# A change to a kernel

A Trainium2 kernel in raw Bass. Each change is traced through the code before it is run; then its result is given, and at the end why.

## The inputs

From the reference program:

~~~python
kernel_name = 'mk_gnn_preln_d2_gnn_r32_10fe89'
~~~

The reference program's inputs, by name, type and shape:

~~~text
x: float32 [50000, 128]
src: int32 [50000]
dst: int32 [50000]
edge_attr_64: float32 [50000, 64]
L0_gnn_Wq: float32 [128, 128]
L0_gnn_bq: float32 [128]
L0_gnn_Wk: float32 [128, 128]
L0_gnn_bk: float32 [128]
L0_gnn_Wv: float32 [128, 128]
L0_gnn_bv: float32 [128]
L0_gnn_Wskip: float32 [128, 128]
L0_gnn_bskip: float32 [128]
L1_gnn_W_kernel: float32 [128, 256]
L1_gnn_W_bias: float32 [256]
L1_gnn_We_kernel: float32 [64, 128]
L1_gnn_We_bias: float32 [128]
~~~

## The kernel

This version passes the check below. Parts that the changes do not touch are left out, as marked.

~~~python
from contextlib import ExitStack
import numpy as np
import concourse.bass as bass
from concourse import mybir
from concourse.alu_op_type import AluOpType as ALU
F32 = mybir.dt.float32
BF16 = mybir.dt.bfloat16
I32 = mybir.dt.int32
ACT = mybir.ActivationFunctionType
AX_X = mybir.AxisListType.X
N, D, E, HEADS, DE = 50000, 128, 50000, 4, 64
CH = D // HEADS
NODES = 100
TILES = N // NODES
WIN = 128
B = 10
BATCHES = TILES // B
PAIRS = B // 2
BH = B * HEADS
FIRST = PAIRS - 1
EPS = 1e-5
BIG = 3.0e38
SCALE = 1.0 / float(np.sqrt(CH))
ROWS = 125
EROWS = E // ROWS
# ... lines 26 to 35 stand in the diff
T_PE = (2, 2)
C_DVE = (STAT_STEPS + 16, STAT_STEPS + 4)
C_ACT = (4, 2)
C_PE = (5, 2)
NEVER = 2.0 * TILES
class Batch:
    def __init__(self, off, i=None):
        self.off, self.i = off, i
    def plus(self, n):
        return Batch(self.off + n, self.i)
    @property
    def par(self):
        return self.off % 2
    @property
    def known(self):
        return self.i is None
    def count(self, per, n):
        return self.off * per + n if self.known else self.i * (2 * per) + (self.off * per + n)
    def half(self, per, n):
        return (self.off // 2) * per + n if self.known else self.i * per + ((self.off // 2) * per + n)
def wait(eng, sem, value):
    if isinstance(value, int) and value <= 0:
        return
    eng.wait_ge(sem, value)
def pairs_ahead(k, j):
    return k.plus(j // PAIRS), j % PAIRS
def exists(k):
    return not k.known or 0 <= k.off < BATCHES
def steps(eng, body, first, last):
    inner = first + 3
    rounds = (last - 4 - inner) // 2
    for n in range(first, inner):
        body(Batch(n))
    with eng.Fori(0, rounds) as i:
        for n in (inner, inner + 1):
            body(Batch(n, i))
    for n in range(inner + 2 * rounds, last + 1):
        body(Batch(n))
def build(nc, x, edges, ea, Wq, bq, Wk, bk, Wv, bv, Ws, bs, W1, b1, We, be, out):
    x1 = nc.dram_tensor("x1_rows", (N, D), F32, kind="Internal").ap()
    starts_dram = nc.dram_tensor("window_starts", (2 * TG, ROWS), I32, kind="Internal").ap()
    with ExitStack() as ctx:
        def sb(name, shape, dt=F32):
            return ctx.enter_context(nc.sbuf_tensor("sb_" + name, shape, dt))
# ... lines 80 to 85 left out
        n0tab = sb("n0tab", [B, BATCHES])
# ... lines 87 to 166 left out
        hT = sb("hT", [128, PAIRS, 2, 2, 128])
        qkv = sb("qkv", [128, 2, B, 3 * D])
        prod = sb("prod", [128, 2, D])
        alpha = sb("alpha", [128, 2, 128])
        fmax = sb("fmax", [BH, WIN])
        smax = sb("smax", [BH, WIN])
        dl = sb("dl", [128, BH])
        vw = sb("vw", [128, 2, B, D + 4])
# ... lines 175 to 185 stand in the diff
        ps_dv, ps_misc, ps_agg, ps_mT = banks[4], banks[5], banks[6], banks[7]
        ps_pair = [ps_agg, ps_mT]
        ps_t1, ps_self, ps_msg = banks[0:2], banks[2:4], [banks[4], banks[6]]
        const_load = sem("const_load")
        const_made = sem("const_made")
        bias_step = sem("bias_step")
        bias_placed = sem("bias_placed")
        search = sem("search")
# ... lines 194 to 204 left out
        class Layer:
            def __init__(self, n):
                def s(name):
                    return sem(f"L{n}_{name}")
# ... lines 209 to 226 left out
                self.hT_sb = s("h_turned_copied")
                self.mT = s("member_turned")
                self.mT_sb = s("member_turned_copied")
                self.qkv = s("qkv_ready")
                self.qkv_sb = s("qkv_copied")
                self.dv = s("skip_and_qe_ready")
                self.tile = s("tile_step")
                self.aT = s("alpha_turned")
                self.maxT = s("max_turned")
                self.mid = s("mid_step")
# ... lines 237 to 242 stand in the diff
                    return sem(f"L{n}_long_{name}")
                self.n = n
                self.rows = s("rows_loaded")
                self.edges = s("edges_loaded")
                self.feat = s("features_loaded")
                self.gathered = s("gathered")
                self.stored = s("stored")
                self.go = s("waits_over")
                self.dve_tile, self.act_tile, self.pe_tile = s("dve_tile"), s("act_tile"), s("pe_tile")
                self.dve, self.act, self.pe = s("dve_chunk"), s("act_chunk"), s("pe_chunk")
                self.first = {
                    "SP": [],
                    "Pool": [],
                    "DVE": [(self.dve_tile, T_DVE[n]), (self.dve, C_DVE[n])],
# ... lines 257 to 259 left out
        L0, L1 = Layer(0), Layer(1)
# ... lines 261 to 263 left out
        def long_tiles(eng, L, S, before, chunk, after):
            for p in range(2):
                eng.wait_ge(L.stored[p], 16 * (BATCHES // 2))
# ... lines 267 to 272 left out
            for primed, by in S.first[eng.engine.name]:
                eng.sem_inc(primed, by)
            with eng.If(count > 0):
                with eng.Fori(1, count + 1) as i:
                    tile = eng.value_load(next_long[0:1, bass.ds(eng.snap(cursor), 1)], min_val=0, max_val=TILES - 1)
                    first = eng.value_load(first_chunk[0:1, bass.ds(tile, 1)], min_val=0, max_val=EROWS - 1)
# ... lines 279 to 281 left out
                    with eng.Fori(first, end) as c:
# ... lines 283 to 289 left out
        def _(sp):
# ... lines 291 to 317 left out
            def batch_starts(k):
                _, found = nc.values_load_multi_w_load_instructions(
                    starts[0:1, bass.ds(k.count(B, 0), B)], engines=(sp.engine,), min_val=0, max_val=E - WIN,
                    skip_runtime_bounds_check_because="counts of edges, held to E - WIN where they were made")
                return found
            def windows(k):
                p = k.par
                wait(sp, L0.idx, k.plus(-2).count(N_IDX, 2))
# ... lines 326 to 330 left out
            def features(k):
                p = k.par
                wait(sp, L1.agg, k.plus(-2).count(B, B))
                sp.wait_ge(starts_in, 16)
                for t, start in enumerate(batch_starts(k)):
                    sp.dma_start(eaw[:, p, t, 0:DE], ea[bass.ds(start, WIN), :]).then_inc(L1.ea[p], 16)
            def nodes(L, k, table, part):
                p = k.par
                first, last = ((0, 2 * FIRST), (2 * FIRST, B))[part]
                wait(sp, L.tile, k.plus(-2).count(N_TILE, 3 * last // 2))
                rows = table[bass.ds(k.count(B * NODES, first * NODES), (last - first) * NODES), :]
                sp.dma_start(xn[:, p, first:last, :], rows.rearrange("(t n) d -> n t d", n=NODES)
                             ).then_inc(L.xn[part][p], 16)
            def store(L, k, table, done_sem, per):
                p = k.par
                sp.wait_ge(done_sem, k.count(per, per))
                rows = table[bass.ds(k.count(B * NODES, 0), B * NODES), :]
                sp.dma_start(rows.rearrange("(t n) d -> n t d", n=NODES), xo[:, p, :, :]).then_inc(L.stored[p], 16)
# ... lines 349 to 361 stand in the diff
                nodes(L0, Batch(0), x, part)
            windows(Batch(1))
# ... lines 364 to 370 stand in the diff
                    sp.sem_inc(S.go, 1)
                    sp.dma_start(xn[:, 0, 0, :], table[bass.ds(tile * NODES, NODES), :]).then_inc(S.rows, 16)
                return before
            def long_edges(S):
                def chunk(c, tile, n):
                    sp.wait_ge(S.dve, n * C_DVE[S.n])
                    sp.sem_inc(S.go, 1)
                    sp.dma_start(chunk_e[:], edges[bass.ds(c * ROWS, ROWS), :]).then_inc(S.edges, 16)
                    if S is S1:
                        sp.dma_start(eaw[0:ROWS, 0, 0, 0:DE], ea[bass.ds(c * ROWS, ROWS), :]).then_inc(S.feat, 16)
                return chunk
            def long_store(S, to):
                def after(i, tile, n):
                    sp.wait_ge(S.dve_tile, i * T_DVE[S.n] + T_DVE[S.n])
                    sp.sem_inc(S.go, 1)
                    sp.dma_start(to[bass.ds(tile * NODES, NODES), :], xo[:, 0, 0, :]).then_inc(S.stored, 16)
# ... lines 387 to 389 left out
            long_tiles(sp, L0, S0, long_rows(L0, S0, x), long_edges(S0), long_store(S0, x1))
            sp.sem_inc(long_done[0], 1)
            sp.wait_ge(long_done[0], 1)
            for part in (0, 1):
                nodes(L1, Batch(0), x1, part)
            nodes(L1, Batch(1), x1, 0)
            features(Batch(0))
            steps(sp, lambda k: step(L1, x1, out, L1.tile, N_OUT, k), 0, BATCHES)
            long_tiles(sp, L1, S1, long_rows(L1, S1, x1), long_edges(S1), long_store(S1, out))
        @block.gpsimd
        def _(pool):
# ... lines 401 to 405 left out
            pool.iota(n0tab[:], pattern=[[B * NODES, BATCHES]], base=0, channel_multiplier=NODES,
# ... lines 407 to 424 left out
                                        ).then_inc(rows_gather, 16)
            def gathers(L, k, table):
                p = k.par
                pool.wait_ge(L.cols, k.count(1, 1))
                for t in range(B):
                    if t % 2 == 0:
                        wait(pool, L.relu, k.plus(-2).count(2 * B, 2 * t + 4))
                        pool.sem_inc(L.pair_free, 1)
# ... lines 433 to 438 stand in the diff
                    pool.wait_ge(S.act, n * C_ACT[S.n])
                    pool.sem_inc(S.go, 1)
                    pool.indirect_dma_start(out=xs[0:ROWS, 0, 0, :], out_offset=None, in_=table,
                                            in_offset=bass.IndirectOffsetOnAxis(ap=chunk_e[:, 0:1], axis=0)
# ... lines 443 to 448 stand in the diff
            long_tiles(pool, L1, S1, None, long_gather(S1, x1), None)
        @block.vector
        def _(dve):
            dve.memset(next_e[:], E).then_inc(list_step, 1)
            dve.memset(weaug[:], 0.0).then_inc(zeroed, 1)
            dve.memset(bsplit[:], 0.0).then_inc(zeroed, 1)
            dve.memset(ones_b[:], 1.0).then_inc(zeroed, 1)
            dve.memset(w1m[:], 0.0).then_inc(zeroed, 1)
# ... lines 457 to 468 left out
            for g in range(TG):
                ins = dve.tensor_scalar(cmp1[:, g, :], ps_misc[0:ROWS, 0:EROWS], thr[:, g:g + 1], None, ALU.is_lt)
            ins.then_inc(search, 1)
            dve.wait_ge(search, 2)
            dve.tensor_reduce(cnt1[:], cmp1[:], AX_X, ALU.add).then_inc(search, 1)
            dve.wait_ge(search, 3)
            dve.tensor_scalar(row_f[:], cnt1[:], -1.0, 0.0, ALU.add, ALU.max)
            dve.tensor_scalar(row_i[:], cnt1[:], -1.0, 0.0, ALU.add, ALU.max).then_inc(search, 1)
            dve.wait_ge(rows_gather, 16 * TG)
            for g in range(TG):
                ins = dve.tensor_scalar(cmp2[:, g, :], row_e[:, g, 1::2], thr[:, g:g + 1], None, ALU.is_lt)
            ins.then_inc(search, 1)
            dve.wait_ge(search, 5)
            dve.tensor_reduce(cnt2[:], cmp2[:], AX_X, ALU.add).then_inc(search, 1)
            dve.wait_ge(search, 6)
            dve.scalar_tensor_tensor(lo_f[:], row_f[:], float(ROWS), cnt2[:], ALU.mult, ALU.add).then_inc(search, 1)
# ... lines 485 to 508 left out
            dve.tensor_tensor(bmsg[:, 0:D], brow[:, 5, :], berow[:], ALU.add).then_inc(bias_step, 1)
            dve.memset(bmsg[:, D:D + 1], 1.0).then_inc(bias_step, 1)
            dve.tensor_copy(w1m[:, 0:D], w1[:, D:2 * D]).then_inc(bias_step, 1)
            def list_long_tiles():
# ... lines 513 to 516 left out
                dve.tensor_scalar(chunk_lo[:], lo, 1.0 / ROWS, -1.0, ALU.mult, ALU.add)
                dve.tensor_scalar(chunk_hi[:], hi, 1.0 / ROWS, 2.0, ALU.mult, ALU.add)
# ... lines 519 to 521 left out
                dve.tensor_scalar(unsorted[:, 1:2], unsorted[:, 0:1], -1.0, 1.0, ALU.mult, ALU.add)
                dve.tensor_scalar(unsorted[:, 2:3], unsorted[:, 0:1], float(EROWS), None, ALU.mult)
# ... lines 524 to 526 left out
                dve.tensor_scalar(first_chunk[:], chunk_lo[:], 0.0, unsorted[:, 1:2], ALU.max, ALU.mult)
                dve.tensor_scalar(end_chunk[:], chunk_hi[:], unsorted[:, 2:3], float(EROWS), ALU.max, ALU.min
                                  ).then_inc(list_step, 1)
                dve.tensor_reduce(long_count_f[:], is_long, AX_X, ALU.add).then_inc(list_step, 1)
                dve.tensor_scalar(later, is_long, -NEVER, NEVER, ALU.mult, ALU.add).then_inc(list_step, 1)
                dve.wait_ge(list_step, 8)
                dve.tensor_copy(long_count[:], long_count_f[:]).then_inc(list_step, 1)
                dve.tensor_tensor(later, later, tile_no[:], ALU.add).then_inc(list_step, 1)
                dve.wait_ge(list_step, 10)
                dve.tensor_tensor_scan(later_min[:, ::-1], zeros[:, ::-1], later[:, ::-1], 2 * NEVER,
                                       ALU.add, ALU.min).then_inc(list_step, 1)
                dve.wait_ge(list_step, 11)
                dve.tensor_scalar(next_long[:], later_min[:], float(TILES - 1), None, ALU.min).then_inc(list_step, 1)
            def idx_rows(k):
                p = k.par
# ... lines 542 to 553 left out
            def gather_cols(L, k):
                dve.wait_ge(L0.idx, k.count(N_IDX, 3))
                wait(dve, L.gat[k.par], k.half(16 * B, 0))
                dve.tensor_scalar(src_idx[:, k.par, :], src_all[:, bass.ds(k.count(B, 0), B)], 0, None, ALU.add
                                  ).then_inc(L.cols, 1)
            def segment_mask(k):
                p = k.par
                dve.wait_ge(L0.spread, k.count(1, 1))
                wait(dve, L0.seg, k.plus(-1).count(N_SEG, N_SEG))
                dve.tensor_copy(drep[:], ps_misc[0:BH, 0:WIN]).then_inc(L0.seg, 1)
                dve.wait_ge(L0.seg, k.count(N_SEG, 1))
                dve.tensor_tensor(dne[:], drep[:, 1:WIN], drep[:, 0:WIN - 1], ALU.not_equal).then_inc(L0.seg, 1)
                dve.wait_ge(L0.seg, k.count(N_SEG, 2))
                dve.tensor_scalar(segm[:, p, 1:WIN], dne[:], -BIG, None, ALU.mult).then_inc(L0.seg, 1)
            def members(L, k, first, last, used):
                p, tiles = k.par, last - first
                dve.wait_ge(L0.idx, k.count(N_IDX, 4))
                wait(dve, L.agg, used)
                dve.tensor_tensor(member[:, p, first:last, :],
                                  drel_all[:, bass.ds(k.count(B, first), tiles)].unsqueeze(2)
                                  .to_broadcast([128, tiles, NODES]),
                                  iota[:].unsqueeze(1).to_broadcast([128, tiles, NODES]), ALU.is_equal
                                  ).then_inc(L.member, 1)
            def source_stats(L, k, first=0, last=B):
                p = k.par
                if first == 0:
                    dve.wait_ge(L.gat[p], k.half(16 * B, 16 * B))
                    wait(dve, L.stat, k.plus(-2).count(N_STAT, 1))
                for t in range(first, last):
                    ins = dve.bn_stats(st[:, p, B + t, :], xs[:, p, t, :])
                if last == B:
                    ins.then_inc(L.bn, 1)
            def node_stats(L, k, part):
                p = k.par
                first, last = ((0, 2 * FIRST), (2 * FIRST, B))[part]
                dve.wait_ge(L.xn[part][p], k.half(16, 16))
                if part == 0:
                    wait(dve, L.stat, k.plus(-2).count(N_STAT, 1))
                for t in range(first, last):
                    ins = dve.bn_stats(st[0:NODES, p, t, :], xn[:, p, t, :])
                if part == 1:
                    ins.then_inc(L.bn, 1)
            def stat_math(n, p, c):
                if n == 0:
                    dve.tensor_tensor(ssum[:, c], st[:, p, c, 1], st[:, p, c, 4], ALU.add)
                    dve.tensor_tensor(sdif[:, c], st[:, p, c, 1], st[:, p, c, 4], ALU.subtract)
                    return dve.tensor_tensor(svar[:, c], st[:, p, c, 2], st[:, p, c, 5], ALU.add)
                if n == 1:
                    dve.scalar_tensor_tensor(sd2[:, c], sdif[:, c], 0.25, sdif[:, c], ALU.mult, ALU.mult)
                    return dve.tensor_scalar(sv2[:, c], svar[:, c], 1.0 / D, EPS, ALU.mult, ALU.add)
                if n == 2:
                    return dve.tensor_tensor(var[:, c], sd2[:, c], sv2[:, c], ALU.add)
                if n == 3:
                    return dve.tensor_scalar(guess[:, 0, c], var[:, c].bitcast(I32), -0.5, RSQRT_BITS,
                                             ALU.mult, ALU.add)
                if n == N_STAT:
                    return dve.scalar_tensor_tensor(shift[:, p, c], ssum[:, c], -0.5, rstd[:, p, c],
                                                    ALU.mult, ALU.mult)
                m = (n - 4) // 3
                y = guess[:, m % 2, c].bitcast(F32)
                if (n - 4) % 3 == 0:
                    return dve.tensor_tensor(nwt[:, 0, c], y, y, ALU.mult)
                if (n - 4) % 3 == 1:
                    return dve.scalar_tensor_tensor(nwt[:, 1, c], nwt[:, 0, c], -0.5, var[:, c], ALU.mult, ALU.mult)
                better = guess[:, (m + 1) % 2, c].bitcast(F32) if m < NEWTON - 1 else rstd[:, p, c]
                return dve.scalar_tensor_tensor(better, nwt[:, 1, c], 1.5, y, ALU.add, ALU.mult)
            def stat_step(L, k, n):
# ... lines 621 to 623 left out
                else:
                    dve.wait_ge(L.stat, k.count(N_STAT, n))
                if n == N_STAT - 1:
                    wait(dve, L.relu, k.plus(-2).count(2 * B, 2 * B))
                stat_math(n, k.par, slice(0, 2 * B)).then_inc(L.shift if n == N_STAT else L.stat, 1)
            def all_stats(L, k):
                source_stats(L, k)
                node_stats(L, k, 0)
                node_stats(L, k, 1)
                for n in range(N_STAT + 1):
                    stat_step(L, k, n)
            def segment_max(k):
                p = k.par
                dve.wait_ge(L0.aT, k.count(1, 1))
                wait(dve, L0.maxT, k.plus(-1).count(1, 1))
                dve.tensor_tensor_scan(fmax[:], segm[:, p, 0:WIN], ps_misc[0:BH, 0:WIN], -BIG, ALU.add, ALU.max
                                       ).then_inc(L0.mid, 1)
                dve.wait_ge(L0.mid, k.count(N_MID, 1))
                dve.tensor_tensor_scan(smax[:, ::-1], segm[:, p, 1:WIN + 1][:, ::-1], fmax[:, ::-1], -BIG,
                                       ALU.add, ALU.max).then_inc(L0.mid, 1)
            def below_max(k):
                p = k.par
# ... lines 646 to 648 left out
            def weigh(k):
                p = k.par
                dve.wait_ge(L0.exp, k.count(1, 1))
                wait(dve, L0.agg, k.plus(-2).count(PAIRS, PAIRS))
                split = dict(h=HEADS)
                dve.tensor_tensor(vw[:, p, :, 0:D].rearrange("e t (h c) -> e t h c", **split),
                                  qkv[:, p, :, 2 * D:3 * D].rearrange("e t (h c) -> e t h c", **split),
                                  vw[:, p, :, D:D + HEADS].unsqueeze(3).to_broadcast([128, B, HEADS, CH]),
                                  ALU.mult).then_inc(L0.mid, 1)
            def pair_scores(k, j):
                p = k.par
                dve.wait_ge(L0.dv, k.count(PAIRS, j + 1))
                dve.wait_ge(L0.qkv_sb, k.count(B, 2 * j + 2))
                wait(dve, L0.tile, k.count(N_TILE, 3 * j))
                t2 = slice(2 * j, 2 * j + 2)
# ... lines 664 to 670 stand in the diff
                dve.wait_ge(L0.tile, k.count(N_TILE, 3 * j + 1))
                if j == 0:
                    wait(dve, L0.mid, k.plus(-2).count(N_MID, 3))
                dve.tensor_reduce(alpha[:, p, 2 * HEADS * j:2 * HEADS * (j + 1)],
                                  prod[:].rearrange("e t (h c) -> e (t h) c", h=HEADS), AX_X, ALU.add
                                  ).then_inc(L0.tile, 1)
            def out_step(k, j, n):
                p = k.par
                t2 = slice(2 * j, 2 * j + 2)
# ... lines 680 to 706 stand in the diff
                def stats(*numbers):
                    for n in numbers:
                        if nxt:
                            stat_step(L0, k.plus(1), n)
# ... lines 711 to 716 stand in the diff
                if nxt:
                    node_stats(L0, k.plus(1), 1)
                stats(0)
                if prev:
                    below_max(k.plus(-1))
                stats(1)
                if this:
                    pair_scores(k, 0)
                stats(2, 3, 4, 5)
                if prev:
                    weigh(k.plus(-1))
                stats(6, 7, 8, 9)
                if this:
                    pair_scores(k, 1)
                stats(10, 11, 12, 13)
                outs(0)
                if nxt:
                    segment_mask(k.plus(1))
                if nxt3:
                    idx_rows(k.plus(3))
                outs(1, 2)
                if this:
                    pair_scores(k, 2)
                if nxt:
                    members(L0, k.plus(1), 0, 6, k.plus(-1).count(PAIRS, 3))
                if nxt3:
                    idx_cols(k.plus(3))
                    gather_cols(L0, k.plus(3))
                outs(3, 4)
                if this:
                    pair_scores(k, 3)
# ... lines 748 to 754 stand in the diff
                gather_cols(L0, Batch(n))
            segment_mask(Batch(0))
            idx_rows(Batch(2))
            idx_cols(Batch(2))
            list_long_tiles()
            members(L0, Batch(0), 0, 6, 0)
# ... lines 761 to 767 stand in the diff
                t2 = slice(2 * j, 2 * j + 2)
                a = ps_self[q][0:NODES, 0:2 * D].rearrange("n (t c) -> n t c", t=2)
                m = ps_msg[q][0:NODES, 0:2 * (D + 4)].rearrange("n (t c) -> n t c", t=2)
                if n == 0:
                    dve.wait_ge(L1.qkv, k.count(B, 2 * j + 2))
                    wait(dve, L1.tile, k.count(N_OUT, 3 * j))
                    dve.tensor_tensor(yself[:], xn[:, p, t2, :], a, ALU.add).then_inc(L1.tile, 1)
                elif n == 1:
                    dve.tensor_scalar(deg[:], m[:, :, D:D + 1], 1.0, None, ALU.max).then_inc(L1.tile, 1)
                else:
# ... lines 778 to 780 left out
                    for t in range(2):
                        ins = dve.scalar_tensor_tensor(xo[:, p, 2 * j + t, :], m[:, t, 0:D], deg[:, t, :],
                                                       yself[:, t, :], ALU.mult, ALU.add)
                    ins.then_inc(L1.tile, 1)
            def step1(k):
                nxt, nxt2, nxt3 = (exists(k.plus(n)) for n in (1, 2, 3))
                def sums(j, first):
                    for n in range(3):
                        sum_step(k, j, n)
                        if nxt and first is not None:
                            stat_step(L1, k.plus(1), first + n)
# ... lines 792 to 809 left out
                if nxt2:
                    source_stats(L1, k.plus(2), 0, 5)
                sums(4, None)
                if nxt2:
                    source_stats(L1, k.plus(2), 5, B)
            def long_node_stats(S):
                def before(i, tile, n):
                    base = i * T_DVE[S.n]
                    dve.wait_ge(S.rows, i * 16)
                    dve.bn_stats(st[0:NODES, 0, 0, :], xn[:, 0, 0, :]).then_inc(S.dve_tile, 1)
                    for m in range(STAT_STEPS):
                        dve.wait_ge(S.dve_tile, base + (1 + m))
                        stat_math(m, 0, slice(0, 1)).then_inc(S.dve_tile, 1)
                    dve.memset(acc[:], 0.0).then_inc(S.dve_tile, 1)
                    dve.memset(run_max[:], -BIG).then_inc(S.dve_tile, 1)
                    dve.wait_ge(S.pe_tile, i * T_PE[S.n] + 2)
                    if S is S0:
                        ins = dve.tensor_tensor(xsk[:, 0, 0, :], xn[:, 0, 0, :], ps_dv[0:NODES, 0:D], ALU.add)
                    else:
                        ins = dve.tensor_tensor(yself[:, 0, :], xn[:, 0, 0, :], ps_self[0][0:NODES, 0:D], ALU.add)
                    ins.then_inc(S.dve_tile, 1)
# ... lines 831 to 839 left out
            def long_source_stats(S, n, first):
                base = n * C_DVE[S.n] + first
# ... lines 842 to 846 left out
            def long_chunk0(c, tile, n):
# ... lines 848 to 850 left out
                dve.tensor_scalar(outside[:], member[0:ROWS, 0, 0, :], -1.0, BIG, ALU.add, ALU.mult).then_inc(S.dve, 1)
                long_source_stats(S, n, 3)
                dve.wait_ge(S.act, n * C_ACT[0] + 3)
                dve.tensor_tensor(prod[0:ROWS, 0, :], ps_dv[0:ROWS, 0:D], qkv[0:ROWS, 0, 0, D:2 * D], ALU.mult
                                  ).then_inc(S.dve, 1)
                dve.wait_ge(S.dve, base + 1)
                dve.tensor_reduce(alpha[0:ROWS, 0, 0:HEADS], prod[0:ROWS, 0, :].rearrange("e (h c) -> e h c", h=HEADS),
                                  AX_X, ALU.add).then_inc(S.dve, 1)
                dve.wait_ge(S.dve, base + 2)
                for h in range(HEADS):
                    ins = dve.scalar_tensor_tensor(masked[:, h, :], member[0:ROWS, 0, 0, :], alpha[0:ROWS, 0, h:h + 1],
                                                   outside[:], ALU.mult, ALU.add)
                ins.then_inc(S.dve, 1)
# ... lines 864 to 878 left out
                dve.tensor_tensor(vw[0:ROWS, 0, 0, 0:D].rearrange("e (h c) -> e h c", h=HEADS),
                                  qkv[0:ROWS, 0, 0, 2 * D:3 * D].rearrange("e (h c) -> e h c", h=HEADS),
                                  vw[0:ROWS, 0, 0, D:D + HEADS].unsqueeze(2).to_broadcast([ROWS, HEADS, CH]),
                                  ALU.mult).then_inc(S.dve, 1)
                dve.tensor_tensor(acc[:, 0:D].rearrange("n (h c) -> n h c", h=HEADS),
                                  acc[:, 0:D].rearrange("n (h c) -> n h c", h=HEADS),
                                  rescale[:].unsqueeze(2).to_broadcast([NODES, HEADS, CH]), ALU.mult)
                dve.tensor_tensor(acc[:, D:D + HEADS], acc[:, D:D + HEADS], rescale[:], ALU.mult).then_inc(S.dve, 1)
                dve.wait_ge(S.dve, base + 11)
                dve.wait_ge(S.pe, n * C_PE[0] + 5)
                dve.tensor_tensor(acc[:], acc[:], ps_agg[0:NODES, 0:D + HEADS], ALU.add).then_inc(S.dve, 1)
            def long_finish0(i, tile, n):
                S, base = S0, i * T_DVE[0] + (STAT_STEPS + 4)
                dve.wait_ge(S.dve, n * C_DVE[0])
                dve.tensor_scalar(den[:, 0, 0, :], acc[:, D:D + HEADS], 1e-16, None, ALU.add).then_inc(S.dve_tile, 1)
# ... lines 894 to 905 stand in the diff
                dve.wait_ge(S1.pe, n * C_PE[1] + 2)
                dve.tensor_tensor(acc[:], acc[:], ps_msg[0][0:NODES, 0:D + HEADS], ALU.add).then_inc(S1.dve, 1)
            def long_finish1(i, tile, n):
                dve.wait_ge(S1.dve, n * C_DVE[1])
                dve.tensor_scalar(deg[:, 0, :], acc[:, D:D + 1], 1.0, None, ALU.max).then_inc(S1.dve_tile, 1)
                dve.wait_ge(S1.dve_tile, i * T_DVE[1] + (STAT_STEPS + 5))
                dve.scalar_tensor_tensor(xo[:, 0, 0, :], acc[:, 0:D], deg[:, 0, :], yself[:, 0, :],
                                         ALU.mult, ALU.add).then_inc(S1.dve_tile, 1)
# ... lines 914 to 920 left out
            source_stats(L1, Batch(1))
            steps(dve, step1, 0, BATCHES - 1)
            long_tiles(dve, L1, S1, long_node_stats(S1), long_chunk1, long_finish1)
        @block.scalar
        def _(act):
            def relu_tile(L, k, j, t, freed_sem, freed):
                p, q, n = k.par, (k.par * PAIRS + j) % 2, 2 * j + t
# ... lines 928 to 939 left out
            def copy_hT(k, j):
                q = (k.par * PAIRS + j) % 2
                act.wait_ge(L0.hT, k.count(PAIRS, j + 1))
                wait(act, L0.dv, k.plus(-1).count(PAIRS, j + 1))
                src = ps_hT[q][:, :].rearrange("c (t s n) -> c t s n", t=2, s=2)
                nc.scalar.copy(hT[:, j, :, 0, 0:NODES], src[:, :, 0, 0:NODES])
                nc.scalar.copy(hT[:, j, :, 1, :], src[:, :, 1, :]).then_inc(L0.hT_sb, 1)
            def copy_qkv(k, j):
                p = k.par
                for t in range(2 * j, 2 * j + 2):
                    act.wait_ge(L0.qkv, k.count(B, t + 1))
                    if t == 0:
                        wait(act, L0.mid, k.plus(-2).count(N_MID, 4))
                    nc.scalar.copy(qkv[:, p, t, :], ps_qkv[t % 2][:, 0:3 * D]).then_inc(L0.qkv_sb, 1)
            def copy_memberT(k, g):
                t, n = 4 * g, min(4, B - 4 * g)
                act.wait_ge(L0.mT, k.count(3, g + 1))
                if g == 0:
                    wait(act, L0.dv, k.plus(-2).count(PAIRS, PAIRS))
                nc.scalar.copy(memberT[:, k.par, t:t + n, :],
                               ps_mT[0:NODES, 0:n * WIN].rearrange("n (t e) -> n t e", e=WIN)).then_inc(L0.mT_sb, 1)
            def exps(k):
                p = k.par
                act.wait_ge(L0.mid, k.count(N_MID, 3))
                wait(act, L0.agg, k.plus(-2).count(PAIRS, PAIRS))
                nc.scalar.activation(vw[:, p, :, D:D + HEADS], dl[:].rearrange("e (t h) -> e t h", h=HEADS),
                                     ACT.Exp, scale=SCALE).then_inc(L0.exp, 1)
            def step0(k):
                this, prev = exists(k), exists(k.plus(-1))
                for j in range(PAIRS):
                    ahead, a = pairs_ahead(k, j + 1)
                    if exists(ahead) and (this or a >= 1):
# ... lines 972 to 975 left out
                    if exists(ahead) and (this or a >= 2):
                        relu_pair(L0, ahead, a, L0.hT, ahead.count(PAIRS, a - 1))
# ... lines 978 to 989 left out
            steps(act, step0, 0, BATCHES)
            def copy_agg(k, t):
                act.wait_ge(L1.agg, k.count(B, t + 1))
                wait(act, L1.qkv, k.count(B, t - 1))
                nc.scalar.copy(aggT[:, t % 2, :, :],
                               ps_t1[t % 2][:, 0:3 * NODES].rearrange("c (s n) -> c s n", s=3)
                               ).then_inc(L1.hT_sb, 1)
            def step1(k):
                for j in range(PAIRS):
                    for t in range(2):
                        ahead, a = pairs_ahead(k, j + 2)
                        if exists(ahead):
                            relu_tile(L1, ahead, a, t, L1.agg, ahead.count(B, 2 * a - 3 + t))
                        ahead, a = pairs_ahead(k, j + 1)
                        if exists(ahead):
                            copy_agg(ahead, 2 * a + t)
            def long_turned_rows(S):
                def before(i, tile, n):
                    act.wait_ge(S.dve_tile, i * T_DVE[S.n] + (1 + STAT_STEPS))
# ... lines 1009 to 1012 left out
                    if S is S0:
# ... lines 1014 to 1042 left out
            steps(act, step1, 0, BATCHES - 1)
            long_tiles(act, L1, S1, long_turned_rows(S1), long_chunk1, None)
        @block.tensor
        def _(pe):
# ... lines 1047 to 1060 left out
            def turn_idx(k):
                p = k.par
                pe.wait_ge(L0.idx, k.count(N_IDX, 2))
                if k.known and k.off < 3:
                    wait(pe, L0.idx, k.plus(-1).count(N_IDX, N_IDX))
                wait(pe, L0.seg, k.plus(-2).count(N_SEG, 1))
# ... lines 1067 to 1070 left out
            def spread_rows(k):
                wait(pe, L0.mid, k.plus(-2).count(N_MID, 3))
                if k.known and k.off < 2:
                    pe.wait_ge(L0.idx, k.plus(1).count(N_IDX, N_IDX))
                nc.tensor.matmul(ps_misc[0:BH, 0:WIN], rep[:], rows_f[:, k.par, 1, :], start=True, stop=True
                                 ).then_inc(L0.spread, 1)
            def turn_members(k, g):
                p, t = k.par, 4 * g
                if g < 2:
                    pe.wait_ge(L0.member, k.count(2, g + 1))
                wait(pe, L0.mT_sb, k.count(3, g))
                if g == 0:
                    wait(pe, L0.fin, k.plus(-2).count(N_FIN, fin_count(3, 2)))
                for n in range(min(4, B - t)):
                    last = nc.tensor.transpose(ps_mT[0:NODES, n * WIN:(n + 1) * WIN], member[:, p, t + n, :], ident[:])
                last.then_inc(L0.mT, 1)
            def turn_h(k, j):
                q = (k.par * PAIRS + j) % 2
                pe.wait_ge(L0.relu, k.count(2 * B, 4 * j + 4))
                wait(pe, L0.hT_sb, k.count(PAIRS, j - 1))
                out4 = ps_hT[q][:, :].rearrange("c (t s n) -> c t s n", t=2, s=2)
                for t in range(2):
                    nc.tensor.transpose(out4[:, t, 0, 0:NODES], hn[:, q, t, :], ident[0:NODES, 0:NODES])
                    last = nc.tensor.transpose(out4[:, t, 1, :], hs[:, q, t, :], ident[:])
                last.then_inc(L0.hT, 1)
            def project(k, j):
                pe.wait_ge(L0.hT_sb, k.count(PAIRS, j + 1))
                for t in range(2):
                    n = 2 * j + t
                    wait(pe, L0.qkv_sb, k.count(B, n - 1))
                    nc.tensor.matmul(ps_qkv[n % 2][:, 0:D], hT[:, j, t, 0, :], w0[:, 0, :], start=True, stop=False)
                    nc.tensor.matmul(ps_qkv[n % 2][:, 0:D], ones_b[:], bsplit[:, 0:D], start=False, stop=True)
                    kv = ps_qkv[n % 2][:, D:3 * D]
                    nc.tensor.matmul(kv, hT[:, j, t, 1, :], w0[:, 1:3, :].rearrange("c j n -> c (j n)"),
                                     start=True, stop=False)
                    nc.tensor.matmul(kv, ones_b[:], bsplit[:, D:3 * D], start=False, stop=True
                                     ).then_inc(L0.qkv, 1)
            def skip_and_qe(k, j):
                p = k.par
                pe.wait_ge(L0.qkv_sb, k.count(B, 2 * j + 2))
                if j == 0:
                    pe.wait_ge(L0.mT_sb, k.count(3, 3))
                    wait(pe, L0.tile, k.plus(-1).count(N_TILE, N_TILE))
                else:
                    pe.wait_ge(L0.tile, k.count(N_TILE, 3 * j - 1))
                for t in range(2):
                    sk = ps_dv[:, t * D:(t + 1) * D]
                    nc.tensor.matmul(sk, hT[:, j, t, 0, :], w0[:, 3, :], start=True, stop=False)
                    nc.tensor.matmul(sk, ones_b[:], bsplit[:, 3 * D:4 * D], start=False, stop=True)
                for t in range(2):
                    last = nc.tensor.matmul(ps_dv[:, (2 + t) * D:(3 + t) * D], memberT[:, p, 2 * j + t, :],
                                            qkv[0:NODES, p, 2 * j + t, 0:D], start=True, stop=True)
                last.then_inc(L0.dv, 1)
            def turn_alpha(k):
                pe.wait_ge(L0.tile, k.count(N_TILE, N_TILE))
                if exists(k.plus(3)):
                    pe.wait_ge(L0.idx, k.plus(3).count(N_IDX, N_IDX))
                elif exists(k.plus(1)):
                    pe.wait_ge(L0.seg, k.plus(1).count(N_SEG, 1))
                nc.tensor.transpose(ps_misc[:, 0:WIN], alpha[:, k.par, :], ident[:]).then_inc(L0.aT, 1)
            def turn_max(k):
                pe.wait_ge(L0.mid, k.count(N_MID, 2))
                pe.sem_inc(L0.small_turn, 1)
                nc.tensor.transpose(ps_misc[:, 0:BH], smax[:], ident[0:BH, 0:BH]).then_inc(L0.maxT, 1)
            def aggregate(k, j):
                p = k.par
                pe.wait_ge(L0.mid, k.count(N_MID, 4))
                if j == 1 and exists(k.plus(1)):
                    pe.wait_ge(L0.mT_sb, k.plus(1).count(3, 3))
                wait(pe, L0.fin, k.count(N_FIN, fin_count(j - 2, 2)) if j > 1 else
                     k.plus(-1).count(N_FIN, fin_count((4, 3)[j], 2)))
                for t in range(2):
                    last = nc.tensor.matmul(ps_pair[j % 2][0:NODES, t * (D + 4):(t + 1) * (D + 4)],
                                            member[:, p, 2 * j + t, :], vw[:, p, 2 * j + t, :],
                                            start=True, stop=True)
                last.then_inc(L0.agg, 1)
            def step0(k):
                this, prev = exists(k), exists(k.plus(-1))
                for j in range(PAIRS):
                    ahead, a = pairs_ahead(k, j + 1)
                    if this and exists(ahead):
# ... lines 1152 to 1158 left out
                    if exists(behind) and (this or j == 0):
# ... lines 1160 to 1166 left out
                    if j == 2 and exists(k.plus(1)):
# ... lines 1168 to 1172 left out
                    if j == 3 and exists(k.plus(3)):
# ... lines 1174 to 1181 left out
            steps(pe, step0, 0, BATCHES)
            def turn_and_sum(k, t):
                p, q = k.par, (k.par * PAIRS + t // 2) % 2
# ... lines 1185 to 1188 left out
                wait(pe, L1.hT_sb, k.count(B, t - 1))
# ... lines 1190 to 1194 left out
            def project1(k, t):
                j, q = t // 2, (k.par * PAIRS + t // 2) % 2
                pe.wait_ge(L1.hT_sb, k.count(B, t + 1))
                if t % 2 == 0:
                    wait(pe, L1.tile, k.count(3 * PAIRS, 3 * (j - 1)))
# ... lines 1200 to 1205 left out
            def step1(k):
                for j in range(PAIRS):
                    ahead, a = pairs_ahead(k, j + 1)
                    for t in range(2):
                        project1(k, 2 * j + t)
                        if exists(ahead):
                            turn_and_sum(ahead, 2 * a + t)
            def long_rows_projected(S):
                def before(i, tile, n):
# ... lines 1215 to 1219 left out
                    if S is S0:
# ... lines 1221 to 1223 left out
                    for to, w, b in targets:
                        nc.tensor.matmul(to[0:NODES, 0:D], rows, w, start=True, stop=False)
                        last = nc.tensor.matmul(to[0:NODES, 0:D], ones_b[:, 0:NODES], bsplit[:, b:b + D],
                                                start=False, stop=True)
                    last.then_inc(S.pe_tile, 1)
                return before
            def long_chunk0(c, tile, n):
# ... lines 1231 to 1243 left out
                for h in range(HEADS):
                    last = nc.tensor.transpose(ps_agg[0:NODES, h * ROWS:(h + 1) * ROWS], masked[:, h, :],
                                               ident[0:ROWS, 0:ROWS])
                last.then_inc(S.pe, 1)
# ... lines 1248 to 1268 left out
            steps(pe, step1, 0, BATCHES - 1)
            long_tiles(pe, L1, S1, long_rows_projected(S1), long_chunk1, None)
_ORDER = ["x", "edges", "edge_attr_64", "L0_gnn_Wq", "L0_gnn_bq", "L0_gnn_Wk", "L0_gnn_bk", "L0_gnn_Wv", "L0_gnn_bv",
          "L0_gnn_Wskip", "L0_gnn_bskip", "L1_gnn_W_kernel", "L1_gnn_W_bias", "L1_gnn_We_kernel", "L1_gnn_We_bias"]
def kernel(**inputs):
# ... lines 1274 to 1278 left out
    ins = {f"in_{n}": arrays[n] for n in _ORDER}
    args = [nc.dram_tensor(n, a.shape, mybir.dt.from_np(a.dtype), kind="ExternalInput").ap() for n, a in ins.items()]
    out = nc.dram_tensor("out_rows", (N, D), F32, kind="ExternalOutput").ap()
    build(nc, *args, out)
    r = run_bass_kernel_spmd(nc, [ins], core_ids=[0])
    return r.results[0]["out_rows"]
~~~

## The check

Each version is built for the chip and then run in the instruction-level simulator with its race detector on. The run must end, and the outputs must be finite and agree with the reference within bounds. A version can fail by a data race, a semaphore race, a deadlock, NaN or inf, wrong values, a read of memory that it has not written, or a refusal by the build. The simulator fills memory that was never written with NaN and refuses most reads of bytes that still belong to an earlier tile. The race detector takes semaphore waits and drains, with what follows from them, as order. Queue order serves between TensorE's matmuls and transposes, except in the row-tile case below; on another engine it does not order a compute instruction's write after an earlier compute instruction's read, whatever the distance. It also counts as data races, when nothing orders them, two engines on one PSUM bank and 32-partition quadrant, reads included; two matmuls from different row tiles of one tiling mode into one bank and quadrant; and two Pool instructions in which different Q7 cores both read or both write the same 16 partitions, the cores being counted from each operand's start partition. A wait on an engine's compute instruction covers its earlier compute instructions. Most reads of SBUF or PSUM bytes last written under another tensor's name are refused, padding included.

## Change 1, to the kernel above

~~~diff
--- before.py
+++ after.py
@@ -26,10 +26,10 @@
 TG = TILES // ROWS
 RSQRT_BITS = float(0x5F3759DF)
 NEWTON = 3
-N_IDX, N_SEG, N_STAT, N_TILE, N_MID, N_FIN = 4, 3, 4 + 3 * NEWTON, 3 * PAIRS, 4, 4 * PAIRS
+N_IDX, N_SEG, N_STAT, N_TILE, N_MID, N_FIN = 4, 3, 4 + 3 * NEWTON, 3 * PAIRS, 4, 3 * PAIRS
 N_OUT = 3 * PAIRS
 def fin_count(j, n):
-    return n + 1 if j == 0 else 4 + 8 * ((j - 1) // 2) + 2 * n + (j - 1) % 2 + 1
+    return n + 1 if j == 0 else 3 + 6 * ((j - 1) // 2) + 2 * n + (j - 1) % 2 + 1
 STAT_STEPS = N_STAT + 1
 T_DVE = (STAT_STEPS + 8, STAT_STEPS + 6)
 T_ACT = (3, 2)
@@ -175,11 +175,10 @@
         xsk = sb("xsk", [NODES, 2, B, D])
         den = sb("den", [NODES, 2, 2, HEADS])
         rden = sb("rden", [NODES, 2, 2, HEADS])
-        att = sb("att", [NODES, 2, 2, D])
+        yself = sb("yself", [NODES, 2, D])
         xo = sb("xo", [NODES, 2, B, D])
         eaw = sb("eaw", [128, 2, B, 128])
         aggT = sb("aggT", [128, 2, 3, NODES])
-        yself = att[:, 0]
         deg = sb("deg", [NODES, 2, 1])
         banks = [bank(f"b{n}") for n in range(8)]
         ps_hT, ps_qkv = banks[0:2], banks[2:4]
@@ -237,6 +236,7 @@
                 self.exp = s("exp_done")
                 self.agg = s("agg_ready")
                 self.fin = s("fin_step")
+                self.added = s("skip_added")
         class LongTiles:
             def __init__(self, n):
                 def s(name):
@@ -349,13 +349,15 @@
             def step(L, table, to, done, per, k):
                 if exists(k.plus(1)):
                     nodes(L, k.plus(1), table, 1)
-                    if L is L1:
-                        features(k.plus(1))
+                if L is L1 and exists(k.plus(-1)):
+                    store(L, k.plus(-1), to, done, per)
+                if L is L1 and exists(k.plus(1)):
+                    features(k.plus(1))
                 if L is L0 and exists(k.plus(4)):
                     windows(k.plus(4))
                 if exists(k.plus(2)):
                     nodes(L, k.plus(2), table, 0)
-                if exists(k.plus(-1)):
+                if L is L0 and exists(k.plus(-1)):
                     store(L, k.plus(-1), to, done, per)
             windows(Batch(0))
             for part in (0, 1):
@@ -364,7 +366,7 @@
             nodes(L0, Batch(1), x, 0)
             windows(Batch(2))
             windows(Batch(3))
-            steps(sp, lambda k: step(L0, x, x1, L0.fin, N_FIN, k), 0, BATCHES)
+            steps(sp, lambda k: step(L0, x, x1, L0.added, 1, k), 0, BATCHES)
             def long_rows(L, S, table):
                 def before(i, tile, n):
                     sp.wait_ge(S.dve_tile, i * T_DVE[S.n])
@@ -433,6 +435,13 @@
                     pool.indirect_dma_start(out=xs[:, p, t, :], out_offset=None, in_=table,
                                             in_offset=bass.IndirectOffsetOnAxis(ap=src_idx[:, p, t:t + 1], axis=0)
                                             ).then_inc(L.gat[p], 16)
+                    if L is L0 and t == 3 and exists(k.plus(-4)):
+                        add_skip(k.plus(-4))
+            def add_skip(k):
+                p = k.par
+                pool.wait_ge(L0.fin, k.count(N_FIN, N_FIN))
+                pool.wait_ge(L0.tile, k.count(N_TILE, N_TILE))
+                pool.tensor_tensor(xo[:, p, :, :], xo[:, p, :, :], xsk[:, p, :, :], ALU.add).then_inc(L0.added, 1)
             def long_gather(S, table):
                 def chunk(c, tile, n):
                     pool.wait_ge(S.edges, n * 16)
@@ -443,6 +452,8 @@
                                             ).then_inc(S.gathered, 16)
                 return chunk
             steps(pool, lambda k: gathers(L0, k, x), 0, BATCHES - 1)
+            for n in range(BATCHES - 4, BATCHES):
+                add_skip(Batch(n))
             long_tiles(pool, L0, S0, None, long_gather(S0, x), None)
             pool.wait_ge(long_done[0], 1)
             steps(pool, lambda k: gathers(L1, k, x1), 0, BATCHES - 1)
@@ -664,7 +675,7 @@
                 dve.tensor_tensor(prod[:], ps_dv[:, 2 * D:4 * D].rearrange("e (t c) -> e t c", t=2),
                                   qkv[:, p, t2, D:2 * D], ALU.mult).then_inc(L0.tile, 1)
                 if j == 0:
-                    wait(dve, L0.fin, k.plus(-2).count(N_FIN, N_FIN))
+                    wait(dve, L0.added, k.plus(-2).count(1, 1))
                 dve.tensor_tensor(xsk[:, p, t2, :], xn[:, p, t2, :],
                                   ps_dv[0:NODES, 0:2 * D].rearrange("e (t c) -> e t c", t=2), ALU.add
                                   ).then_inc(L0.tile, 1)
@@ -680,27 +691,24 @@
                 a = ps_pair[j % 2][0:NODES, 0:2 * (D + 4)].rearrange("n (t c) -> n t c", t=2)
                 if n == 0:
                     dve.wait_ge(L0.agg, k.count(PAIRS, j + 1))
-                    wait(dve, L0.fin, k.count(N_FIN, (0, 4, 4, 12, 12)[j]))
+                    wait(dve, L0.fin, k.count(N_FIN, (0, 3, 3, 9, 9)[j]))
                 else:
                     dve.wait_ge(L0.fin, k.count(N_FIN, fin_count(j, n - 1)))
                 if n == 0:
                     ins = dve.tensor_scalar(den[:, j % 2], a[:, :, D:D + HEADS], 1e-16, None, ALU.add)
                 elif n == 1:
                     ins = dve.reciprocal(rden[:, j % 2], den[:, j % 2])
-                elif n == 2:
-                    ins = dve.tensor_tensor(att[:, j % 2].rearrange("n t (h c) -> n t h c", h=HEADS),
-                                            a[:, :, 0:D].rearrange("n t (h c) -> n t h c", h=HEADS),
-                                            rden[:, j % 2].unsqueeze(3).to_broadcast([NODES, 2, HEADS, CH]), ALU.mult)
                 else:
                     if j == 0:
                         wait(dve, L0.stored[p], k.half(16, 0))
-                        dve.wait_ge(L0.tile, k.count(N_TILE, N_TILE))
-                    ins = dve.tensor_tensor(xo[:, p, t2, :], att[:, j % 2], xsk[:, p, t2, :], ALU.add)
+                    ins = dve.tensor_tensor(xo[:, p, t2, :].rearrange("n t (h c) -> n t h c", h=HEADS),
+                                            a[:, :, 0:D].rearrange("n t (h c) -> n t h c", h=HEADS),
+                                            rden[:, j % 2].unsqueeze(3).to_broadcast([NODES, 2, HEADS, CH]), ALU.mult)
                 ins.then_inc(L0.fin, 1)
             def step0(k):
                 this, prev, nxt, nxt2, nxt3 = (exists(k.plus(n)) for n in (0, -1, 1, 2, 3))
                 def outs(*pairs):
-                    for n in range(4):
+                    for n in range(3):
                         for j in pairs:
                             if prev:
                                 out_step(k.plus(-1), j, n)
@@ -711,6 +719,7 @@
                 if prev:
                     pair_scores(k.plus(-1), PAIRS - 1)
                 if nxt:
+                    source_stats(L0, k.plus(1), 5, B)
                     node_stats(L0, k.plus(1), 0)
                 if prev:
                     segment_max(k.plus(-1))
@@ -748,7 +757,7 @@
                 if nxt:
                     members(L0, k.plus(1), 6, B, k.plus(-1).count(PAIRS, PAIRS))
                 if nxt2:
-                    source_stats(L0, k.plus(2))
+                    source_stats(L0, k.plus(2), 0, 5)
             for n in range(2):
                 idx_rows(Batch(n))
                 idx_cols(Batch(n))
@@ -761,7 +770,7 @@
             members(L0, Batch(0), 6, B, 0)
             all_stats(L0, Batch(0))
             gather_cols(L0, Batch(2))
-            source_stats(L0, Batch(1))
+            source_stats(L0, Batch(1), 0, 5)
             steps(dve, step0, 0, BATCHES)
             def sum_step(k, j, n):
                 p, q = k.par, (k.par * PAIRS + j) % 2
@@ -894,12 +903,12 @@
                 dve.wait_ge(S.dve_tile, base + 1)
                 dve.reciprocal(rden[:, 0, 0, :], den[:, 0, 0, :]).then_inc(S.dve_tile, 1)
                 dve.wait_ge(S.dve_tile, base + 2)
-                dve.tensor_tensor(att[:, 0, 0, :].rearrange("n (h c) -> n h c", h=HEADS),
+                dve.tensor_tensor(xo[:, 0, 0, :].rearrange("n (h c) -> n h c", h=HEADS),
                                   acc[:, 0:D].rearrange("n (h c) -> n h c", h=HEADS),
                                   rden[:, 0, 0, :].unsqueeze(2).to_broadcast([NODES, HEADS, CH]), ALU.mult
                                   ).then_inc(S.dve_tile, 1)
                 dve.wait_ge(S.dve_tile, base + 3)
-                dve.tensor_tensor(xo[:, 0, 0, :], att[:, 0, 0, :], xsk[:, 0, 0, :], ALU.add).then_inc(S.dve_tile, 1)
+                dve.tensor_tensor(xo[:, 0, 0, :], xo[:, 0, 0, :], xsk[:, 0, 0, :], ALU.add).then_inc(S.dve_tile, 1)
             def long_chunk1(c, tile, n):
                 long_members(S1, tile, n)
                 long_source_stats(S1, n, 2)
~~~

### Trace

1. The hunks in order.
 - `N_FIN` goes from 20 to 15, and `fin_count` has new constants.
 - `att` is removed, and `yself` becomes its own SBUF tensor [100, 2, 128].
 - Each layer gains the semaphore `added`.
 - SP `step`: the L1 store moves before `features`, while the L0 store stays last.
 - The L0 store now waits on `L0.added`, 1 per batch.
 - Pool: `gathers` calls `add_skip(k.plus(-4))` after t == 3, and `add_skip` reads `xo` and `xsk` and writes `xo`.
 - A Pool tail calls `add_skip` for the last four batches.
 - `pair_scores` waits on `added` before writing `xsk`.
 - `out_step` has three steps, and step 2 writes `xo` from PSUM.
 - `source_stats` is split into 0..5 and 5..B.
 - The long-tile finish writes `xo` in place of `att`.

2. Do the new `fin` counts match the issue order? `outs(0)` issues n = 0, 1, 2, giving 1, 2, 3. `outs(1, 2)` alternates the pairs: j=1 gets 4, 6, 8 and j=2 gets 5, 7, 9. `outs(3, 4)` gives 10 to 15. `fin_count(1,0)` = 3+0+0+0+1 = 4, `fin_count(2,2)` = 3+0+4+1+1 = 9, and `fin_count(3,2)` = 3+6+4+0+1 = 14. The n == 0 waits (0, 3, 3, 9, 9) are the ends of the preceding groups. Step 2 is still the last PSUM read, so the PE waits on `fin_count(..., 2)` in `aggregate` and `turn_members` still cover the read.

3. Is the bn split sound? Batch 1 gets tiles 0..4 before the loop. Step 0 then runs `source_stats(L0, k.plus(1), 5, B)` for it. Batch k+2 gets its first half in step k and its second half in step k+1, ahead of `node_stats(..., 1)` and `stats(0)`. The first half waits for all 16*B of the gather on the same engine, so the second half needs no wait of its own. `L.bn` still rises twice per batch. The consuming wait is in left-out lines 621 to 623, but the count per batch is unchanged.

4. Is the Pool operand use legal? `xo` and `xsk` are fp32 SBUF tensors on 100 partitions from 0, so no PSUM is involved. Each Q7 core works on its own 16 partitions and the in-place add uses identical indices. The Trainium skill's GPSIMD page warns only about partitions that a different core wrote. None are here.

5. Could the steady state deadlock? `pair_scores(k, 0)` waits for `added` >= k-1, which `add_skip(k-2)` raises inside `gathers(k+2)`. That call needs `cols` for k+2 (DVE step k-1), relu(k) at 8, and `fin(k-2)` and `tile(k-2)` at their ends (both DVE step k-1). The printed waits give no dependence on DVE step k. The ACT order of relu is partly left out. At the tail, `gathers(499)` runs `add_skip(495)` and then 496 to 499 follow. `pair_scores(499, 0)` needs `fin(497)`, made in DVE step 498. No cycle appears in the printed lines.

6. Does `exists(k.plus(-4))` guard the first batches? Pool runs `steps(pool, ..., 0, BATCHES - 1)` with last = 499. In `steps`, `inner = first + 3` = 3 and rounds = (499-4-3)//2 = 246. Batches 0, 1, 2 are known, so k-4 is -4, -3, -2 and `exists` is False. The loop then builds `Batch(3, i)` and `Batch(4, i)`. For the first, `k.plus(-4)` is `Batch(-1, i)`. `exists` is `not k.known or 0 <= k.off < BATCHES`, and `known` is False, so it returns True. One body serves every trip, so trip i = 0 also runs it: this is an add for batch -1.

7. Is that call stopped by its waits? `k.count(N_FIN, N_FIN)` with off = -1 is i*30 + (-15+15), which is 0 at i = 0. The `tile` wait is likewise 0. Both pass at once. `p` is -1 % 2 = 1. The instruction executed is `xo[:, 1] = xo[:, 1] + xsk[:, 1]`, and then `added` rises to 1. Trip i = 1 gives off -1 + 2 = batch 1, which is right, as are all later trips. Only the first is spurious.

8. Who wrote those bytes by then? The Pool reaches this point in `gathers(3)` after t = 3, behind `cols` for batch 3 (DVE step 0) and relu(1) >= 8. The first write of `xo[:, 1]` is `out_step(1, 0, 2)` in DVE step 2. DVE step 1 ends with `source_stats(L0, Batch(3), 0, 5)`, which waits for `gat` of batch 3. That includes the gathers for t = 4..9, which the Pool issues after the spurious add. So the Pool has issued the add before DVE can get to step 2. Issue is not completion, yet nothing holds the add back, so its read of `xo[:, 1]` meets memory never written. `xo` is a fresh tensor name; no printed line initialises it. The simulator fills it with NaN.

9. Is there a race as well? `xsk[:, 1]` is first written by `pair_scores(1, j)` in DVE step 1. Its `added` wait for off -1 has value 0 and is skipped, and the Pool's `tile` wait is 0. Neither side waits for the other, so the Pool read and the DVE write are unordered. The chain to dv(1, 0) puts that DVE write probably later than the Pool read, so the unwritten read would come first.

10. What does the extra increment do? `added` runs one ahead until the end, at 501 instead of 500. `store(0)` waits for `added` >= 1, which the spurious add meets, so SP may store batch 0 before its skip is added. `pair_scores(2, 0)` also waits for 1 and may overwrite `xsk[:, 0]` before `add_skip(0)` reads it. These are later races or wrong rows.

11. Remaining places. `yself` now has its own 1 KiB per partition, the same size as the half of `att` it used. The net change is a saving. The long finish writes `xo[:, 0, 0]` after `long_tiles` waited for `L.stored`, and its last in-place add waits `base + 3`. In L1 the store of k-1 before `features(k+1)` waits for L1.tile of batch k-1. That depends on features of k-1, issued earlier, so no cycle shows.

12. Weighing: the arithmetic of counts, the split and the steady-state order hold. The fault is the fourth batch of look-back against three peeled batches. On the first loop trip the Pool adds two SBUF regions that nothing has written, `xo[:, 1]` in any practical schedule. That is met before the data race on `xsk[:, 1]` and before the early store. The forecast is a failure at the read of unwritten `xo`, with a reported data race as the nearest alternative, and NaN on the way as another face of the same read.

Verdict before the run: it reads memory that it has not written, or goes out of bounds (chance of passing: 4 in 100).

### Result

The version read memory that it had not written, or went out of bounds.

~~~text
RuntimeError: Attempt to read data for sbuf tensor sb_xo (id: 99) accessed memory that's uninitialized
~~~

## Trying a fix

Step 6 found this fault, and steps 7 and 8 follow it to the unwritten `sb_xo` of the message: `add_skip` looks back four batches, `steps` peels three. Pool's layer 0 run needs four known batches; issuing `Batch(0)` before `steps` supplies them without touching other engines' loops.

~~~diff
--- before.py
+++ after.py
@@ -452,5 +452,6 @@
                                             ).then_inc(S.gathered, 16)
                 return chunk
-            steps(pool, lambda k: gathers(L0, k, x), 0, BATCHES - 1)
+            gathers(L0, Batch(0), x)
+            steps(pool, lambda k: gathers(L0, k, x), 1, BATCHES - 1)
             for n in range(BATCHES - 4, BATCHES):
                 add_skip(Batch(n))
~~~

Starting at 1, `steps` peels batches 1, 2 and 3 and its loop covers 4 to 493, so the look-back runs from 0 to 489; the peeled end adds 490 to 495 and the tail 496 to 499. That makes 500 increments, one per batch, which also closes the early store and the `xsk` overwrite. The remaining risk is a race or cyclic wait that the first message hid, perhaps through a left-out line; the printed waits show none. Chance of passing: 86 in 100.

The patched version passed the check.

The run confirms that the patch cures the fault, with no added wait and nothing of the change given up; it was not run on a chip. The forecast's numbers are false: `BATCHES` is 500 // 10 = 50, so the loop covers "4 to 493" should read 4 to 43, look-backs are 0 to 39, the peeled end adds 40 to 45, the tail 46 to 49, and "500 increments" is 50. The change's other hunks were not tested alone.

## Why change 1 failed

The rule comes from the code. `exists` answers `not k.known or 0 <= k.off < BATCHES`, so a batch inside `Fori` always exists, and a look-back there that issues work under this test may reach no further than the number of batches issued ahead of the loop. Before the change, no printed Pool instruction looked back further than two batches.

A chip would be harmed too (not run): the phantom add also increments `L0.added`, so `store(0)` may pass before batch 0 has its skip, and the same lead persists afterwards.

The trace in hindsight. The forecast was right, by the real cause: steps 6 to 8 decided it. The false numbers come from BATCHES, which is 500 // 10 = 50. Step 6: "last = 499" and "(499-4-3)//2 = 246"; the true values are 49 and 21. Step 5: "`gathers(499)` runs `add_skip(495)` and then 496 to 499 follow"; it is `gathers(49)`, `add_skip(45)`, then 46 to 49, and `pair_scores(49, 0)` needs `fin(47)`, made in DVE step 48. Step 10: "at 501 instead of 500"; it is 51 against 50. None of these touches the finding. Steps 3 and 5 rested partly on left-out lines, and step 9's "probably later" is a guess. The `xsk` race and early store of steps 9 and 10 were not run to a message; the patched version has neither, as the phantom add is gone.

To carry over. When a change adds a look-back inside a peeled and looped schedule whose existence test is always true in the loop, compare the look-back distance with the number of peeled batches, and evaluate the waits at trip 0: a negative batch can give a wait of zero.
